# A change to a kernel

A Trainium2 kernel in raw Bass. Each change is traced through the code before it is run; then its result is given, and at the end why.

## The inputs

From the reference program:

~~~python
kernel_name = 'mk_adaln_ffn_d1_seqx_r8_3a8685'
~~~

The reference program's inputs, by name, type and shape:

~~~text
x: float32 [32, 32, 512]
itok_B_0_23: int32 [32]
L0_cond_W: float32 [512, 512]
L0_cond_b: float32 [512]
L0_cond_lora_As: float32 [32, 512, 16]
L0_cond_lora_Bs: float32 [32, 16, 512]
L0_ffn_router_w: float32 [512, 16]
L0_ffn_router_b: float32 [16]
L0_ffn_router_bias: float32 [16]
L0_ffn_ew1: float32 [16, 512, 128]
L0_ffn_eb1: float32 [16, 128]
L0_ffn_ew2: float32 [16, 512, 128]
L0_ffn_eb2: float32 [16, 128]
L0_ffn_ew3: float32 [16, 128, 512]
L0_ffn_eb3: float32 [16, 512]
L0_ffn_sw1: float32 [512, 256]
L0_ffn_sb1: float32 [256]
L0_ffn_sw2: float32 [512, 256]
L0_ffn_sb2: float32 [256]
L0_ffn_sw3: float32 [256, 512]
L0_ffn_sb3: float32 [512]
~~~

## The kernel

This version passes the check below. Parts that the changes do not touch are left out, as marked.

~~~python
from contextlib import ExitStack
import concourse.bass as bass
from concourse import mybir
F32 = mybir.dt.float32
F32R = mybir.dt.float32r
I32 = mybir.dt.int32
U32 = mybir.dt.uint32
BF16 = mybir.dt.bfloat16
ALU = mybir.AluOpType
ACT = mybir.ActivationFunctionType
AX = mybir.AxisListType
P = 128
SEQS, SEQ_LEN, DIM = 32, 32, 512
T = SEQS * SEQ_LEN
TILES = T // P
KC = DIM // P
SLOTS, RANK = 32, 16
LORA_SCALE = 32 / RANK
SEQ_PER_GROUP = P // RANK
COLS, QUARTER = 32, P // 32
GROUPS_L = SEQS * RANK // P
GT = T // GROUPS_L
E, INTER, SHARED = 16, 128, 256
GROUPS, PER_GROUP, LIM, K = 4, 4, 2, 2
PAIRS = 4
TOP = 8
BLOCKS = (K * T + E * (P - 1)) // P
FULL = K * T // P
BPAD = 32
W12 = KC * 2 * INTER
IC = SHARED // P
HALF = T // 2
XCHUNKS = GROUPS_L + 1
WARM_UP = 10
LOW_ON_PE = (5, 6, 7)
STACK = 96
BIG = 3.0e38
UNROLL = 4
AHEAD = UNROLL + 2
XT_RING = 4
EXPERTS_PER_LOAD = 4
ARENA_KIB = 180
LOOP_END = BLOCKS - BLOCKS % UNROLL
DRAINED = BLOCKS - LOOP_END
Y_RING = UNROLL
LOOP_AT, LEFT_AT, LOW_AT = range(BPAD, BPAD + 3)
STORED_AT = BPAD + 4
LOW_STORED_AT = STORED_AT + TILES // 2 * Y_RING
LOW_BLOCKS = (K * T - T) // P
UPPER_W12 = E // 2 * W12
STAGES = TILES // 2 + 1
assert E // 2 == TILES == 2 * GROUPS_L
assert K <= LIM and 2 * PAIRS == TILES and P == 1 << 7
assert LOOP_END == 28 and DRAINED == UNROLL - 1 == 3 and FULL % UNROLL == 0
def program(nc, x, xT, seq_slot, condWT, cond_b, lora, router_w, router_b, router_bias,
            w12, b12, w3, b3s, sw12, sb12, sw3, out):
    xt_rows = nc.dram_tensor("xt_rows", (T, DIM), F32, kind="Internal").ap()
    y_rows = nc.dram_tensor("y_rows", (K * T + BLOCKS * P, DIM), F32, kind="Internal").ap()
    with ExitStack() as ctx:
        def sb(name, shape, dt=F32):
            return ctx.enter_context(nc.sbuf_tensor(name, shape, dt))
        def sem(name):
            return ctx.enter_context(nc.semaphore(name))
        bank = [ctx.enter_context(nc.psum_tensor(f"bank{i}", [P, 512], F32)) for i in range(8)]
        rw_raw = sb("rw_raw", [P, KC, E])
        rw_split = sb("rw_split", [P, KC, 2, E], F32R)
        b3s_raw = sb("b3s_raw", [STACK, DIM])
        b3s_split = sb("b3s_split", [STACK, DIM], F32R)
        condb_sb = sb("condb_sb", [P, DIM])
        rbias_sb = sb("rbias_sb", [P, E])
        sb12_sb = sb("sb12_sb", [P, 2, IC])
        b12_sb = sb("b12_sb", [P, E * 2])
        b12_now = sb("b12_now", [P, 2, 2])
# ... lines 74 to 84 left out
        def at(kib, name, shape, dt=F32):
            return nc.alloc_sbuf_tensor_at(name, shape, dt, offset=arena_at + kib * 1024)
        xT_split = [(at(32 + 8 * g, f"xT_h{g}", [P, 2, KC, P], F32R), at(36 + 8 * g, f"xT_l{g}", [P, 2, KC, P], F32R))
                    for g in range(GROUPS_L)]
# ... lines 89 to 91 left out
        condW_split = at(64, "condW_h", [P, KC, DIM], F32R), at(72, "condW_l", [P, KC, DIM], F32R)
# ... lines 93 to 100 left out
        x_sb = at(112, "x_sb", [P, TILES, DIM])
# ... lines 102 to 107 left out
        sw3_split = at(148, "sw3_h", [P, IC, DIM], F32R), at(144, "sw3_l", [P, IC, DIM], F32R)
# ... lines 109 to 116 left out
        hsT_split = at(152, "hsT_h", [P, IC, T], F32R), at(160, "hsT_l", [P, IC, T], F32R)
# ... lines 118 to 129 left out
        cols = sb("cols", [P, BPAD])
# ... lines 131 to 134 left out
        both = sb("both", [P, E])
# ... lines 136 to 147 left out
        val = sb("val", [P, K, TILES])
# ... lines 149 to 153 left out
        gateT = sb("gateT", [STACK, T], F32R)
# ... lines 155 to 192 left out
        sw12_in, experts_in = sem("sw12_in"), sem("experts_in")
        lora_in = [sem(f"lora_in{g}") for g in range(GROUPS_L)]
        condW_hi, condW_done, rw_hi, rw_done = sem("condW_hi"), sem("condW_done"), sem("rw_hi"), sem("rw_done")
        xT_hi, xT_done, sw12_hi, sw12_done = sem("xT_hi"), sem("xT_done"), sem("sw12_hi"), sem("sw12_done")
        loraA_copied, both_ready, xt_whole, loraB_hi, loraB_done = (
            sem("loraA_copied"), sem("both_ready"), sem("xt_whole"), sem("loraB_hi"), sem("loraB_done"))
# ... lines 199 to 206 left out
        logits_done, shifted, exp_done, dve_step = sem("logits_done"), sem("shifted"), sem("exp_done"), sem("dve_step")
# ... lines 208 to 221 left out
            sem("w12_ready"))
        b12_ready = sem("b12_ready")
        y_done, y_copied = sem("y_done"), sem("y_copied")
        y_scattered = [sem(f"y_scattered{s}") for s in range(Y_RING)]
        shared_done = sem("shared_done")
        diag_ready = sem("diag_ready")
        low_in = sem("low_in")
        high_in = [sem(f"high_in{n}") for n in range(TILES // 2)]
        acc_done, out_stored = sem("acc_done"), sem("out_stored")
        def xT_place(g):
            return xT_raw2 if g == 2 else xT_raw[:, g % 3]
        def xt_place(i):
            return xt_ring[i % XT_RING // 2][:, i % 2, :]
        def y_place(s):
            return y_ring[s % Y_RING // 2][:, s % 2, :]
        def stored(eng, at, least):
            return [eng.value_load(eid[0:1, at + s:at + s + 1], min_val=16 * least // Y_RING,
                                   max_val=16 * -(-BLOCKS // Y_RING)) for s in range(Y_RING)]
        def cond_bank(i):
            return bank[(0, 1, 7)[i % 3]]
        def hidden_bank(u, m):
            return bank[((7, 0), (2, 3), (1, 5), (7, 6))[u][m]]
        def gate_bank(s):
            return bank[2 + s % 2]
        def up_bank(s):
            return bank[(7, 4)[s % 2]]
        def shared_bank(i):
            return bank[(7, 0, 1, 2, 3, 4, 5, 6)[i]]
        def low_tiles(first, i, n=1):
            return low_sb[:, bass.ds(first + i * DIM, n * DIM)]
        def low_at(eng):
            return eng.value_load(eid[0:1, LOW_AT:LOW_AT + 1], min_val=0, max_val=UPPER_W12)
        def last_group(eng):
            return eng.value_load(eid[0:1, LOOP_AT:LOOP_AT + 1], min_val=FULL - UNROLL, max_val=LOOP_END - UNROLL)
        def blocks_left(eng):
            return eng.value_load(eid[0:1, LEFT_AT:LEFT_AT + 1], min_val=0, max_val=DRAINED)
        def each_group(eng, first, top, group):
            with eng.Fori(first, FULL, UNROLL) as b:
                group(b)
            with eng.If(top >= FULL):
                with eng.Fori(FULL, LOOP_END, UNROLL) as b:
                    with eng.If(b < top + UNROLL):
                        group(b)
        def drained(eng, left, drain):
            for n in range(1, DRAINED + 1):
                with eng.If(left == n):
                    drain(n)
        def load_experts(eng, first, last, w_sb, w):
            n, width = min(EXPERTS_PER_LOAD, last - first), w.shape[-1]
            for e in range(first, last, n):
                eng.dma_start(w_sb[:, e * width:(e + n) * width].rearrange("p (e c) -> p e c", e=n),
                              w[e:e + n].rearrange("e p c -> p e c")).then_inc(experts_in, 16)
        def xT_chunk(c):
            return (0, slice(c, c + 1)) if c < 2 else (c - 1, slice(0, 2))
        block = ctx.enter_context(nc.Block())
        @block.sync
        def _(sp):
            def load_xT(c):
                g, tiles = xT_chunk(c)
                if c == 4:
                    sp.wait_ge(xT_done, 2)
                    sp.wait_ge(lh_done, 1)
                sp.dma_start(xT_place(g)[:, tiles],
                             xT.rearrange("(g i) p k t -> g p i k t", i=2)[g][:, tiles]).then_inc(xT_in[c], 16)
            load_xT(0)
            sp.dma_start(slot_i[:], seq_slot).then_inc(seq_in, 16)
            load_xT(1)
            sp.dma_start(condW_raw[:, 3, :], condWT[3]).then_inc(condW_in[3], 16)
            load_xT(2)
            sp.dma_start(condb_sb[:], cond_b.partition_broadcast(P)).then_inc(small_in, 16)
            sp.dma_start(rw_raw[:], router_w).then_inc(small_in, 16)
            sp.dma_start(rb_col[:], router_b).then_inc(small_in, 16)
            sp.dma_start(rbias_sb[:], router_bias.partition_broadcast(P)).then_inc(small_in, 16)
            sp.dma_start(sb12_sb[:], sb12).then_inc(small_in, 16)
            sp.dma_start(b12_sb[:], b12).then_inc(small_in, 16)
            sp.dma_start(b3s_raw[:], b3s).then_inc(b3s_in, 16)
            load_xT(3)
            sp.wait_ge(condW_done, KC)
            sp.dma_start(sw12_raw[:], sw12).then_inc(sw12_in, 16)
            sp.dma_start(sw3_raw[:], sw3).then_inc(sw3_in, 16)
            load_xT(4)
            for i in range(TILES):
                sp.wait_ge(xt_ready, i + 1)
                sp.dma_start(xt_rows[i * P:(i + 1) * P, :], xt_place(i)).then_inc(xt_stored[i % XT_RING], 16)
                if i % 2 == 1:
                    sp.wait_ge(cond_done, i + 1)
                    load_experts(sp, E // 2 + i - 1, E // 2 + i + 1, w12_sb, w12)
            sp.wait_ge(sw12_done, 2)
            sp.wait_ge(xT_done, XCHUNKS)
            load_experts(sp, 0, E, w3_sb, w3)
            sp.wait_ge(sh_up_done, 2 * IC)
            sp.wait_ge(low_known, 1)
            first = low_at(sp)
            low_counts = stored(sp, LOW_STORED_AT, LOW_BLOCKS)
            counts = [stored(sp, STORED_AT + n * Y_RING, LOW_BLOCKS) for n in range(TILES // 2)]
            for i in range(TILES):
                sp.wait_ge(y_copied, UNROLL + i)
                sp.dma_start(x_sb[:, i, :], x[i * P:(i + 1) * P, :]).then_inc(x_in, 16)
            by_tile = y_rows[0:K * T, :].rearrange("(k i p) d -> k p i d", k=K, p=P)
            for s in range(Y_RING):
                sp.wait_ge(y_scattered[s], low_counts[s])
                sp.sem_inc(low_stored, 1)
            sp.wait_ge(low_stored, Y_RING)
            for n in range(TILES // 2):
                sp.dma_start(low_tiles(first, 2 * n, 2).rearrange("p (i d) -> p i d", i=2), by_tile[0][:, 2 * n:2 * n + 2]
                             ).then_inc(low_in, 16)
            for n in range(TILES // 2):
                for s in range(Y_RING):
                    sp.wait_ge(y_scattered[s], counts[n][s])
                    sp.sem_inc(rows_stored[n], 1)
                sp.wait_ge(rows_stored[n], Y_RING)
                sp.dma_start(low_tiles(first, TILES + 2 * n, 2).rearrange("p (i d) -> p i d", i=2),
                             by_tile[1][:, 2 * n:2 * n + 2]).then_inc(high_in[n], 16)
            for n in range(TILES):
                sp.wait_ge(acc_done, n + 1)
                sp.dma_start(out[n * P:(n + 1) * P, :], x_sb[:, n, :]).then_inc(out_stored, 16)
            sp.wait_ge(out_stored, 16 * TILES)
        @block.gpsimd
        def _(pool):
            pool.iota(part_i[:], pattern=[[0, 1]], base=0, channel_multiplier=1).then_inc(consts_ready, 1)
            pool.iota(cols_i[:], pattern=[[1, P]], base=0, channel_multiplier=0).then_inc(consts_ready, 1)
            pool.iota(slot_no_i[:], pattern=[[P, BPAD]], base=0, channel_multiplier=1).then_inc(consts_ready, 1)
            pool.memset(ident[:], 0.0).then_inc(pool_step, 1)
            pool.memset(lmask[:], LORA_SCALE).then_inc(pool_step, 1)
            pool.memset(ones[:], 1.0).then_inc(pool_step, 1)
            pool.memset(tri16[:], 1.0).then_inc(pool_step, 1)
            pool.memset(tmp[:], 0.0).then_inc(pool_step, 1)
            pool.wait_ge(pool_step, 5)
            pool.affine_select(out=ident[:], in_=ident[:], compare_op=ALU.not_equal, fill=1.0, base=0,
                               pattern=[[-1, P]], channel_multiplier=1).then_inc(consts_ready, 1)
            pool.affine_select(out=lmask[:], in_=lmask[:], compare_op=ALU.is_ge, fill=0.0, base=0,
                               pattern=[[-RANK, SEQ_PER_GROUP], [0, SEQ_LEN]],
                               channel_multiplier=1).then_inc(pool_step, 1)
            pool.wait_ge(pool_step, 6)
            pool.affine_select(out=lmask[:], in_=lmask[:], compare_op=ALU.is_ge, fill=0.0, base=RANK - 1,
# ... lines 357 to 360 left out
            def gather_lora(g):
                if g >= 2:
                    pool.wait_ge(loraA_turned, g - 1)
                    pool.wait_ge(loraB_done, g - 1)
                pool.indirect_dma_start(lora_raw[:, g % 2, :], None, lora,
                                        bass.IndirectOffsetOnAxis(ap=lora_row[:, g:g + 1], axis=0)).then_inc(lora_in[g], 16)
            pool.wait_ge(lora_row_ready, 1)
            gather_lora(0)
# ... lines 369 to 387 left out
            def gather(b):
                if b >= 4:
                    pool.wait_ge(xg_turned, b - 3)
                pool.indirect_dma_start(xg_sb[:, b % 4, :], None, xt_rows,
                                        bass.IndirectOffsetOnAxis(ap=slot_tok[:, b:b + 1], axis=0)
                                        ).then_inc(gathered[b % 4], 16)
            def scatter(b):
                pool.wait_ge(y_copied, b + 1)
                pool.indirect_dma_start(y_rows, bass.IndirectOffsetOnAxis(ap=slot_row[:, b:b + 1], axis=0),
                                        y_place(b), None).then_inc(y_scattered[b % Y_RING], 16)
            def group(g):
                for b in range(g * UNROLL, (g + 1) * UNROLL):
                    if b + AHEAD < BPAD:
                        gather(b + AHEAD)
                    scatter(b)
# ... lines 403 to 420 left out
        def _(act):
            def hi_xT(c):
                g, tiles = xT_chunk(c)
                act.wait_ge(xT_in[c], 16)
                act.copy(xT_split[g][0][:, tiles], xT_place(g)[:, tiles]).then_inc(xT_hi, 1)
            def hi_condW(k):
                act.wait_ge(condW_in[k], 16)
                act.copy(condW_split[0][:, k, :], condW_raw[:, k, :]).then_inc(condW_hi, 1)
            def hi_lora(g):
                act.wait_ge(loraA_turned, g + 1)
                if g >= 1:
                    act.wait_ge(lh_done, g)
                act.copy(loraA_sb[:], bank[5][:].rearrange("p (k r) -> p k r", k=KC)).then_inc(loraA_copied, 1)
                if g >= 2:
                    act.wait_ge(cond_done, 2 * g - 2)
                act.copy(loraB_split[0][:, g % 2], lora_raw[:, g % 2, DIM:2 * DIM]).then_inc(loraB_hi, 1)
            def hi_lhT(g):
                act.wait_ge(lh_masked, g + 1)
                if g >= 1:
                    act.wait_ge(cond_done, 2 * g)
                act.copy(lhT_split[0][:, 0:P], lhT_sb[:, 0:P]).then_inc(lhT_hi, 1)
            def hi_xtT(i):
                act.wait_ge(xt_turned, i + 1)
                n, t = i * P // HALF, i * P % HALF
                if i >= 2:
                    act.wait_ge(lgT_done, i // 2)
                    act.wait_ge(xtT_done, i - 1)
                act.copy(xtT_whole[i % 2][:], bank[2 + i % 2][:].rearrange("p (k t) -> p k t", k=KC)).then_inc(xt_whole, 1)
                act.wait_ge(xt_whole, i + 1)
                act.copy(xtT_split[n][0][:, :, t:t + P], xtT_whole[i % 2][:]).then_inc(xtT_hi, 1)
            def exps(q):
                tiles = slice(2 * q, 2 * q + 2)
                act.wait_ge(shifted, q + 1)
                act.activation(ex[:, tiles], lgs[:, tiles], ACT.Exp).then_inc(exp_done, 1)
            def copy_lgT(q):
                act.wait_ge(lgT_done, q + 1)
                act.activation(lgT[:], bank[6][:, 0:2 * P], ACT.Identity, bias=rb_col[:, 0:1]).then_inc(lgT_copied, 1)
# ... lines 458 to 460 left out
            act.wait_ge(xT_in[0], 16)
            act.copy(xT_split[0][0][:, 0, 0:KC // 2], xT_raw[:, 0, 0, 0:KC // 2]).then_inc(first_hi, 1)
            act.copy(xT_split[0][0][:, 0, KC // 2:], xT_raw[:, 0, 0, KC // 2:]).then_inc(xT_hi, 1)
            hi_condW(1)
            hi_xT(1)
# ... lines 466 to 493 left out
            def gate_silu(u):
                act.wait_ge(sh_gate_done, u + 1)
                if u >= 2:
                    act.wait_ge(sh_hidden, u - 1)
                act.activation(sg_sb[:, u % 2, :], hidden_bank(u, 0)[:], ACT.Silu,
                               bias=sb12_sb[:, 0, u % IC:u % IC + 1]).then_inc(sh_silu, 1)
            def hi_hs(u):
                act.wait_ge(sh_hidden, u + 1)
                n, c = u // IC, u % IC
                act.copy(hsT_split[0][:, c, n * HALF:(n + 1) * HALF], hsT_sb[:, c, n * HALF:(n + 1) * HALF]).then_inc(hs_hi, 1)
            gate_silu(0)
            gate_silu(1)
# ... lines 506 to 513 left out
            act.wait_ge(sw3_in, 16)
            act.copy(sw3_split[0][:], sw3_raw[:]).then_inc(sw3_hi, 1)
            act.wait_ge(b3s_in, 16)
            act.copy(b3s_split[:], b3s_raw[:]).then_inc(b3s_hi, 1)
            def copy_xgT(b, s):
                act.wait_ge(xg_turned, b + 1)
                act.copy(xgT_sb[:, s % 2], bank[s % 2][:].rearrange("p (k t) -> p k t", k=KC)).then_inc(xgT_copied, 1)
            def expert_of(b):
                return act.value_load(eid[0:1, bass.ds(b, 1)], min_val=0, max_val=E - 1)
            def take_w12(b, s, e):
                if not (isinstance(b, int) and b < 2):
                    act.wait_ge(up_half, b - 1)
                act.copy(w12_now[:, s % 2, :], w12_sb[:, bass.ds(e * W12, W12)]).then_inc(w12_ready, 1)
            def take_b12(b, s, e):
                if not (isinstance(b, int) and b < 2):
                    act.wait_ge(h_ready, b - 1)
                act.copy(b12_now[:, s % 2, :], b12_sb[:, bass.ds(2 * e, 2)]).then_inc(b12_ready, 1)
            def silu(b, s):
                act.wait_ge(b12_ready, b + 1)
                act.wait_ge(gate_half, b + 1)
                act.activation(glT_sb[:, s % 2, :], gate_bank(s)[:, 0:P], ACT.Silu, bias=b12_now[:, s % 2, 0:1]
                               ).then_inc(act_ready, 1)
            def steps(b, s):
                e = expert_of(b + 2)
                copy_xgT(b + 2, s + 2)
                take_w12(b + 2, s + 2, e)
                silu(b + 1, s + 1)
                take_b12(b + 2, s + 2, e)
            act.wait_ge(eid_ready, 1)
            act.wait_ge(experts_in, 16 * ((E + E // 2) // EXPERTS_PER_LOAD + E // 2 // 2))
            act.wait_ge(sh_up_done, IC)
            e = expert_of(0)
            take_w12(0, 0, e)
# ... lines 547 to 550 left out
            take_b12(1, 1, e)
            act.wait_ge(sh_up_done, 2 * IC)
            copy_xgT(0, 0)
            copy_xgT(1, 1)
            for n in range(2):
                act.wait_ge(gateT_done, n + 1)
                act.copy(gateT[:, n * 512:(n + 1) * 512], bank[4 + n][0:STACK, :]).then_inc(gateT_copied, 1)
            silu(0, 0)
            hi_hs(2)
            hi_hs(3)
            top = last_group(act)
            left = blocks_left(act)
            def group(b):
                for s in range(UNROLL):
                    steps(b + s, s)
            def drain(n):
                for s in range(n):
                    if s + 2 < n:
                        e = expert_of(top + (UNROLL + s + 2))
                        copy_xgT(top + (UNROLL + s + 2), s + 2)
                        take_w12(top + (UNROLL + s + 2), s + 2, e)
                    if s + 1 < n:
                        silu(top + (UNROLL + s + 1), s + 1)
                    if s + 2 < n:
                        take_b12(top + (UNROLL + s + 2), s + 2, e)
            each_group(act, 0, top, group)
            drained(act, left, drain)
            for n, i in enumerate(LOW_ON_PE):
                act.activation(diag[:, n, :], ident[:], ACT.Copy, scale=val[:, 0, i:i + 1]).then_inc(diag_ready, 1)
        @block.vector
        def _(dve):
            made = [0]
            def then(ins):
                made[0] += 1
                ins.then_inc(dve_step, 1)
                dve.wait_ge(dve_step, made[0])
            def over_tiles(ap, n=TILES):
                return ap.unsqueeze(1).to_broadcast([P, n, E])
            def over_experts(ap, n=TILES):
                return ap.unsqueeze(2).to_broadcast([P, n, E])
            dve.memset(lhT_sb[:, 0:P], 0.0).then_inc(zeros_ready, 1)
            dve.wait_ge(consts_ready, 3)
            then(dve.tensor_scalar(part16_i[:], part_i[:], RANK - 1, None, ALU.bitwise_and))
            then(dve.tensor_copy(part16[:], part16_i[:]))
            dve.wait_ge(seq_in, 16)
            then(dve.tensor_copy(slot_f[:], slot_i[:]))
            then(dve.tensor_scalar(slot_f2[:], slot_f[:], float(RANK), None, ALU.mult))
            dve.tensor_scalar(lora_row[:], slot_f2[:], part16[:, 0:1], None, ALU.add).then_inc(lora_row_ready, 1)
            def rest(lo, whole, hi, made_sem):
                dve.tensor_tensor(lo, whole, hi.bitcast(F32), ALU.subtract).then_inc(made_sem, 1)
            def lo_condW(k):
                dve.wait_ge(condW_hi, k + 1)
                rest(condW_split[1][:, k, :], condW_raw[:, k, :], condW_split[0][:, k, :], condW_done)
            def lo_xT(c):
                g, tiles = xT_chunk(c)
                hi, lo = xT_split[g]
                dve.wait_ge(xT_hi, c + 1)
                rest(lo[:, tiles], xT_place(g)[:, tiles], hi[:, tiles], xT_done)
            def lo_lora(g):
                dve.wait_ge(loraB_hi, g + 1)
                rest(loraB_split[1][:, g % 2], lora_raw[:, g % 2, DIM:2 * DIM], loraB_split[0][:, g % 2], loraB_done)
            def mask_lh(g):
                dve.wait_ge(lh_done, g + 1)
                halves = "p (h t) -> p h t"
                dve.tensor_tensor(lhT_sb[:, 0:P].rearrange(halves, h=2),
                                  bank[4][:, 0:P // 2].unsqueeze(1).to_broadcast([P, 2, P // 2]),
                                  lmask[:, 0:QUARTER].rearrange("p q r -> p (q r)").rearrange(halves, h=2), ALU.mult
                                  ).then_inc(lh_masked, 1)
                dve.wait_ge(lhT_hi, g + 1)
                rest(lhT_split[1][:, 0:P], lhT_sb[:, 0:P], lhT_split[0][:, 0:P], lhT_done)
            def add_cond(i):
                dve.wait_ge(cond_done, i + 1)
                if i >= XT_RING:
                    dve.wait_ge(xt_stored[i % XT_RING], 16 * (i // XT_RING))
                dve.tensor_tensor(xt_place(i), cond_bank(i)[:], condb_sb[:], ALU.add).then_inc(xt_ready, 1)
            def lo_xtT(i):
                dve.wait_ge(xtT_hi, i + 1)
                n, t = i * P // HALF, i * P % HALF
                rest(xtT_split[n][1][:, :, t:t + P], xtT_whole[i % 2][:], xtT_split[n][0][:, :, t:t + P], xtT_done)
            lg = bank[6][:, 2 * P:3 * P].rearrange("p (i e) -> p i e", e=E)
            def shift_logits(q):
                tiles = slice(2 * q, 2 * q + 2)
                dve.wait_ge(logits_done, q + 1)
                then(dve.tensor_reduce(red[:, tiles], lg[:, tiles], AX.X, ALU.max))
                dve.tensor_tensor(lgs[:, tiles], lg[:, tiles], over_experts(red[:, tiles], 2), ALU.subtract).then_inc(shifted, 1)
# ... lines 636 to 658 left out
            rest(xT_split[0][1][:, 0, 0:KC // 2], xT_raw[:, 0, 0, 0:KC // 2], xT_split[0][0][:, 0, 0:KC // 2], first_done)
            dve.wait_ge(xT_hi, 1)
            rest(xT_split[0][1][:, 0, KC // 2:], xT_raw[:, 0, 0, KC // 2:], xT_split[0][0][:, 0, KC // 2:], xT_done)
            lo_condW(1)
# ... lines 663 to 705 left out
            def hidden(u):
                dve.wait_ge(sh_up_done, u + 1)
                dve.wait_ge(sh_silu, u + 1)
                n, c = u // IC, u % IC
                dve.scalar_tensor_tensor(out=hsT_sb[:, c, n * HALF:(n + 1) * HALF], in0=hidden_bank(u, 1)[:],
                                         scalar=sb12_sb[:, 1, c:c + 1], in1=sg_sb[:, u % 2, :],
                                         op0=ALU.add, op1=ALU.mult).then_inc(sh_hidden, 1)
            dve.wait_ge(consts_ready, 8)
            choose(PAIRS - 2)
# ... lines 715 to 731 left out
            NJ = K * TILES
# ... lines 733 to 773 left out
            LAST, LOW = TILES // 2 - 1, TILES // 2
# ... lines 775 to 790 left out
            def times_up(b, s):
                dve.wait_ge(up_half, b + 1)
                dve.wait_ge(act_ready, b + 1)
                dve.scalar_tensor_tensor(out=hT_sb[:, s % 2, :], in0=up_bank(s)[:, 0:P], scalar=b12_now[:, s % 2, 1:2],
                                         in1=glT_sb[:, s % 2, :], op0=ALU.add, op1=ALU.mult).then_inc(h_ready, 1)
            def copy_y(b, s):
                dve.wait_ge(y_done, b + 1)
                if not (isinstance(b, int) and b < Y_RING):
                    dve.wait_ge(y_scattered[s % Y_RING], (b - s % Y_RING) * (16 // Y_RING))
                dve.tensor_copy(y_place(s), bank[5 + s % 2][:]).then_inc(y_copied, 1)
            times_up(0, 0)
            def rest_hs(u):
                dve.wait_ge(hs_hi, u + 1)
                n, c = u // IC, u % IC
                unit = (slice(None), c, slice(n * HALF, (n + 1) * HALF))
                rest(hsT_split[1][unit], hsT_sb[unit], hsT_split[0][unit], hs_done)
            def rest_sw3(c):
                dve.wait_ge(sw3_hi, 1)
                rest(sw3_split[1][:, c, :], sw3_raw[:, c, :], sw3_split[0][:, c, :], sw3_done)
            def rest_b3s():
                dve.wait_ge(b3s_hi, 1)
                dve.tensor_tensor(b3s_split[32:64, :], b3s_raw[32:64, :], b3s_split[32:64, :].bitcast(F32), ALU.subtract
                                  ).then_inc(b3s_done, 1)
            for b in range(2 * UNROLL):
# ... lines 815 to 827 left out
                if b == 6:
                    first = low_at(dve)
            def group(b):
                for s in range(UNROLL):
                    times_up(b + (s + 1), s + 1)
                    copy_y(b + s, s)
            def drain(n):
                for s in range(n):
                    if s + 1 < n:
                        times_up(top + (UNROLL + s + 1), s + 1)
                    copy_y(top + (UNROLL + s), s)
            each_group(dve, 2 * UNROLL, top, group)
            drained(dve, left, drain)
            dve.wait_ge(x_in, 16 * TILES)
            added = {}
            def add(i, ins):
                made[0] += 1
                added[i] = made[0]
                ins.then_inc(dve_step, 1)
            def add_low(i):
                add(i, dve.scalar_tensor_tensor(out=x_sb[:, i, :], in0=low_tiles(first, i), scalar=val[:, 0, i:i + 1],
                                                in1=x_sb[:, i, :], op0=ALU.mult, op1=ALU.add))
            def add_high(i):
                dve.wait_ge(high_in[i // 2], 16)
                if i in added:
                    dve.wait_ge(dve_step, added[i])
                add(i, dve.scalar_tensor_tensor(out=x_sb[:, i, :], in0=low_tiles(first, TILES + i), scalar=val[:, 1, i:i + 1],
                                                in1=x_sb[:, i, :], op0=ALU.mult, op1=ALU.add))
            def add_shared(i):
                dve.wait_ge(shared_done, i + 1)
                dve.wait_ge(dve_step, added[i])
                dve.tensor_tensor(x_sb[:, i, :], x_sb[:, i, :], shared_bank(i)[:], ALU.add).then_inc(acc_done, 1)
            dve.wait_ge(low_in, 16 * TILES // 2)
            add_low(0)
            add_low(1)
            add_high(0)
            add_high(1)
            add_shared(0)
            add_low(2)
            add_shared(1)
            add_high(2)
            add_low(3)
            add_shared(2)
            add_high(3)
            add_low(4)
            add_shared(3)
            add_high(4)
            add_high(5)
            add_shared(4)
            add_high(6)
            add_shared(5)
            add_high(7)
            add_shared(6)
            add_shared(7)
        @block.tensor
        def _(pe):
            def product(out, a, b, start, stop):
                for n, (p, q) in enumerate(((0, 0), (0, 1), (1, 0))):
                    mm = pe.matmul(out, a[p], b[q], start=(start and n == 0), stop=(stop and n == 2))
                return mm
            def xT_tile(k, i):
                return [part[:, i % 2, k, :] for part in xT_split[i // 2]]
            def cond_w_first():
                w_hi, w_lo = (part[:, 0, :] for part in condW_split)
                x_hi, x_lo = xT_tile(0, 0)
                pe.wait_ge(condW_hi, 1)
                pe.wait_ge(first_hi, 1)
                pe.matmul(cond_bank(0)[:], x_hi, w_hi, start=True, stop=False)
                pe.wait_ge(condW_done, 1)
                pe.matmul(cond_bank(0)[:], x_hi, w_lo, start=False, stop=False)
                pe.wait_ge(first_done, 1)
                pe.matmul(cond_bank(0)[:], x_lo, w_hi, start=False, stop=False)
            def cond_w(i, first, last):
                if i == 0 and first == KC // 2:
                    pe.wait_ge(xT_done, 1)
                if first == 0:
                    pe.wait_ge(xT_done, i + 1 if i < 2 else i // 2 + 2)
                    if i >= 3:
                        pe.wait_ge(xt_ready, i - 2)
                for k in range(first, last):
                    if i == 0:
                        pe.wait_ge(condW_done, k + 1)
                    product(cond_bank(i)[:], xT_tile(k, i), [part[:, k, :] for part in condW_split],
                            start=(k == 0), stop=False)
            def turn_lora(g):
                pe.wait_ge(lora_in[g], 16)
                for k in range(KC):
                    mm = pe.transpose(bank[5][:, k * P:(k + 1) * P], lora_raw[:, g % 2, k * P:(k + 1) * P], ident[:])
                mm.then_inc(loraA_turned, 1)
            def lora_h(g):
                pe.wait_ge(loraA_copied, g + 1)
                if g == 0:
                    pe.wait_ge(xT_in[0], 16)
                pe.wait_ge(xT_in[g + 1], 16)
                for k in range(KC):
                    for c in range(QUARTER):
                        cols, t = slice(c * COLS, (c + 1) * COLS), c % 2 * P // 2
                        mm = pe.matmul(bank[4][cols, 0:P // 2], loraA_sb[:, k, cols],
                                       xT_place(g)[:, c // 2, k, t:t + P // 2], start=(k == 0), stop=(k == KC - 1))
                mm.then_inc(lh_done, 1)
            def cond_lora(g):
                pe.wait_ge(lhT_done, g + 1)
                pe.wait_ge(loraB_done, g + 1)
                for n, (p, q) in enumerate(((0, 0), (0, 1), (1, 0))):
                    for i in range(2 * g, 2 * g + 2):
                        rows = slice(i % 2 * P // 2, (i % 2 + 1) * P // 2)
                        mm = pe.matmul(cond_bank(i)[:], lhT_split[p][rows, 0:P], loraB_split[q][rows, g % 2, :],
                                       start=False, stop=(n == 2))
                        if n == 2:
                            mm.then_inc(cond_done, 1)
            def turn_xt(i):
                pe.wait_ge(xt_ready, i + 1)
                if i >= 2:
                    pe.wait_ge(xt_whole, i - 1)
                for k in range(KC):
                    mm = pe.transpose(bank[2 + i % 2][:, k * P:(k + 1) * P], xt_place(i)[:, k * P:(k + 1) * P], ident[:])
                mm.then_inc(xt_turned, 1)
            def logits_turned(q):
                pe.wait_ge(xt_whole, 2 * q + 2)
                if q >= 1:
                    pe.wait_ge(shifted, q)
                for i in range(2):
                    for k in range(KC):
                        mm = pe.matmul(bank[6][k * COLS:(k + 1) * COLS, i * P:(i + 1) * P],
                                       rw_split[:, k].rearrange("p m e -> p (m e)").bitcast(F32), xtT_whole[i][:, k, :],
                                       start=True, stop=True)
                mm.then_inc(lgT_done, 1)
            def logits(q):
                if q == 0:
                    pe.wait_ge(both_ready, 1)
                pe.wait_ge(lgT_copied, q + 1)
                for i in range(2 * q, 2 * q + 2):
                    mm = pe.matmul(bank[6][:, 2 * P + i * E:2 * P + (i + 1) * E], lgT[:, (i % 2) * P:(i % 2 + 1) * P],
                                   both[:], start=True, stop=True)
                mm.then_inc(logits_done, 1)
            def shared_up(u, parts=(0, 1), first=0, last=KC):
                n, c = u // IC, u % IC
                if first == 0:
                    pe.wait_ge(xtT_done, (n + 1) * TILES // 2)
                if u == 3 and first == 0 and parts[0] == 0:
                    pe.wait_ge(sh_hidden, 1)
                for m in parts:
                    if u == 3 and m == 1:
                        pe.wait_ge(slot_tok_ready, 1)
                    for k in range(first, last):
                        mm = product(hidden_bank(u, m)[:], [part[:, m, k, c * P:(c + 1) * P] for part in sw12_split],
                                     [part[:, k, :] for part in xtT_split[n]], start=(k == 0), stop=(k == KC - 1))
                    if last == KC:
                        mm.then_inc((sh_gate_done, sh_up_done)[m], 1)
            pe.wait_ge(zeros_ready, 1)
            for _ in range(WARM_UP):
                pe.matmul(bank[7][:, 0:P], lhT_sb[:, 0:P], lhT_sb[:, 0:P], start=True, stop=True)
            cond_w_first()
            cond_w(0, 1, KC // 2)
            cond_w(1, 0, KC // 2)
            cond_w(0, KC // 2, KC)
            cond_w(1, KC // 2, KC)
            pe.wait_ge(consts_ready, 4)
            turn_lora(0)
            cond_w(2, 0, KC // 2)
            lora_h(0)
            for i in range(TILES):
                g = i // 2 + 1
                if i == 0:
                    cond_w(2, KC // 2, KC)
                if i % 2 == 0:
                    cond_lora(i // 2)
                if 0 < i < TILES - 2:
                    cond_w(i + 2, KC // 2, KC)
                if i == TILES - 2:
                    pe.wait_ge(sw12_done, 2)
                if i >= TILES - 2:
                    shared_up(0, (0,), (i - TILES + 2) * KC // 2, (i - TILES + 3) * KC // 2)
                if i % 2 == 0 and i >= 2:
                    logits_turned((i - 2) // 2)
                if i % 2 == 0 and g < GROUPS_L:
                    turn_lora(g)
                if i % 2 == 1 and g < GROUPS_L:
                    lora_h(g)
                turn_xt(i)
                if i + 3 < TILES:
                    cond_w(i + 3, 0, KC // 2)
                if i == 1:
                    pe.wait_ge(rw_done, 1)
                if i % 2 == 0 and i >= 2:
                    logits((i - 2) // 2)
            shared_up(0, (1,), 0, KC // 2)
# ... lines 1015 to 1024 left out
            mm.then_inc(counts_done, 1)
            pe.matmul(bank[4][:, 0:P], upper_b[:], chosen[:].rearrange("p i e -> p (i e)"), start=True, stop=False)
            for i in range(TILES - 1):
                n = TILES - 1 - i
                mm = pe.matmul(bank[4][:, (i + 1) * E:P], ones_b[:], chosen[:, i, :].unsqueeze(1).to_broadcast([P, n, E]),
                               start=False, stop=(i == TILES - 2))
            mm.then_inc(ranks_done, 1)
            shared_up(1, (1,))
# ... lines 1033 to 1044 left out
            def turn_xg(b, s):
                pe.wait_ge(gathered[s % 4], ((b - s % 4) + 4) * 4)
                for k in range(KC):
                    mm = pe.transpose(bank[s % 2][:, k * P:(k + 1) * P], xg_sb[:, s % 4, k * P:(k + 1) * P], ident[:])
                mm.then_inc(xg_turned, 1)
            def expert_of(b):
                return pe.value_load(eid[0:1, bass.ds(b, 1)], min_val=0, max_val=E - 1)
            def up(b, s):
                pe.wait_ge(xgT_copied, b + 1)
                pe.wait_ge(w12_ready, b + 1)
                if isinstance(b, int) and b == 0:
                    pe.wait_ge(sh_silu, 4)
                if isinstance(b, int) and b == 1:
                    pe.wait_ge(gateT_copied, 1)
                for m, (half, half_done) in enumerate(((gate_bank(s), gate_half), (up_bank(s), up_half))):
                    for k in range(KC):
                        mm = pe.matmul(half[:, 0:P], w12_now[:, s % 2, (2 * k + m) * INTER:(2 * k + m + 1) * INTER],
                                       xgT_sb[:, s % 2, k, :], start=(k == 0), stop=(k == KC - 1))
                    mm.then_inc(half_done, 1)
            def down(b, s):
                e = expert_of(b)
                pe.wait_ge(h_ready, b + 1)
                if isinstance(b, int) and b < 2:
                    pe.wait_ge((gateT_copied, sh_hidden)[b], (2, 4)[b])
                else:
                    pe.wait_ge(y_copied, b - 1)
                pe.matmul(bank[5 + s % 2][:], hT_sb[:, s % 2, :], w3_sb[:, bass.ds(e * DIM, DIM)],
                          start=True, stop=True).then_inc(y_done, 1)
            def steps(b, s):
                turn_xg(b + 2, s + 2)
                up(b + 1, s + 1)
                down(b, s)
# ... lines 1077 to 1088 left out
            for b in range(UNROLL):
# ... lines 1090 to 1094 left out
                if b == 2:
                    pe.wait_ge(low_known, 1)
                    first = low_at(pe)
            def group(b):
                for s in range(UNROLL):
                    steps(b + s, s)
            def drain(n):
                for s in range(n):
                    b = top + (UNROLL + s)
                    if s + 2 < n:
                        turn_xg(b + 2, s + 2)
                    if s + 1 < n:
                        up(b + 1, s + 1)
                    down(b, s)
            each_group(pe, UNROLL, top, group)
            drained(pe, left, drain)
            pe.wait_ge(xgT_copied, top + (UNROLL + 2))
            pe.sem_inc(ahead_read, 1)
            pe.wait_ge(h_ready, top + (UNROLL + 1))
            pe.sem_inc(ahead_read, 1)
            pe.wait_ge(ahead_read, 2)
            pe.wait_ge(sw3_done, IC)
            pe.wait_ge(hs_done, 2 * IC)
            pe.wait_ge(b3s_done, 1)
            for i in range(TILES):
                if shared_bank(i) in (bank[5], bank[6]):
                    pe.wait_ge(acc_done, 1)
                for c in range(IC):
                    product(shared_bank(i)[:], [part[:, c, i * P:(i + 1) * P] for part in hsT_split],
                            [part[:, c, :] for part in sw3_split], start=(c == 0), stop=False)
                mm = pe.matmul(shared_bank(i)[:], gateT[:, i * P:(i + 1) * P], b3s_split[:], start=False,
                               stop=(i not in LOW_ON_PE))
                if i in LOW_ON_PE:
                    n = LOW_ON_PE.index(i)
                    pe.wait_ge(diag_ready, n + 1)
                    pe.wait_ge(low_in, 16 * TILES // 2)
                    mm = pe.matmul(shared_bank(i)[:], diag[:, n, :], low_tiles(first, i), start=False, stop=True)
                mm.then_inc(shared_done, 1)
def kernel(x, itok_B_0_23, L0_cond_W, L0_cond_b, L0_cond_lora_As, L0_cond_lora_Bs, L0_ffn_router_w,
           L0_ffn_router_b, L0_ffn_router_bias, L0_ffn_ew1, L0_ffn_eb1, L0_ffn_ew2, L0_ffn_eb2, L0_ffn_ew3,
           L0_ffn_eb3, L0_ffn_sw1, L0_ffn_sb1, L0_ffn_sw2, L0_ffn_sb2, L0_ffn_sw3, L0_ffn_sb3):
    import numpy as np
    import concourse.bacc as bacc
    from concourse.bass_utils import run_bass_kernel_spmd
    def chunks(w):
        w = np.asarray(w)
        return w.reshape(-1, P, w.shape[-1]).transpose(1, 0, 2)
    xf = np.asarray(x).reshape(T, DIM)
    w12 = np.concatenate([np.asarray(L0_ffn_ew1), np.asarray(L0_ffn_ew2)], axis=-1)
    w12 = w12.reshape(E, KC, P, 2 * INTER).transpose(0, 2, 1, 3).reshape(E, P, W12)
    b3s = np.concatenate([np.asarray(L0_ffn_eb3), np.asarray(L0_ffn_sb3)[None]], axis=0)
    b3s = np.tile(np.pad(b3s, ((0, 32 - E - 1), (0, 0))), (3, 1))
    laid = {
        "x": xf,
        "xT": xf.reshape(TILES, P, KC, P).transpose(0, 3, 2, 1),
        "seq_slot": np.repeat(np.asarray(itok_B_0_23), RANK).reshape(GROUPS_L, P).T,
        "condWT": np.asarray(L0_cond_W).T.reshape(KC, P, DIM),
        "cond_b": np.asarray(L0_cond_b),
        "lora": np.concatenate([np.asarray(L0_cond_lora_As).transpose(0, 2, 1),
                                np.asarray(L0_cond_lora_Bs)], axis=-1).reshape(SLOTS * RANK, 2 * DIM),
        "router_w": chunks(L0_ffn_router_w),
        "router_b": np.concatenate([np.asarray(L0_ffn_router_b), np.zeros(P - E, np.float32)])[:, None],
        "router_bias": np.asarray(L0_ffn_router_bias),
        "w12": w12,
        "b12": np.stack([np.asarray(L0_ffn_eb1).T, np.asarray(L0_ffn_eb2).T], axis=-1).reshape(P, 2 * E),
        "w3": np.asarray(L0_ffn_ew3),
        "b3s": b3s,
        "sw12": np.stack([chunks(L0_ffn_sw1), chunks(L0_ffn_sw2)], axis=1),
        "sb12": np.stack([np.asarray(L0_ffn_sb1).reshape(IC, P).T, np.asarray(L0_ffn_sb2).reshape(IC, P).T], axis=1),
        "sw3": chunks(L0_ffn_sw3),
    }
    nc = bacc.Bacc("TRN2", target_bir_lowering=False, num_devices=1)
    arrays, args = {}, []
    for name, a in laid.items():
        a = np.ascontiguousarray(a)
        arrays[f"in_{name}"] = a
        args.append(nc.dram_tensor(f"in_{name}", a.shape, mybir.dt.from_np(a.dtype), kind="ExternalInput").ap())
    args.append(nc.dram_tensor("out_0", (T, DIM), F32, kind="ExternalOutput").ap())
    program(nc, *args)
    r = run_bass_kernel_spmd(nc, [arrays], core_ids=[0])
    return r.results[0]["out_0"].reshape(SEQS, SEQ_LEN, DIM)
~~~

## The check

Each version is built for the chip and then run in the instruction-level simulator with its race detector on. The run must end, and the outputs must be finite and agree with the reference within bounds. A version can fail by a data race, a semaphore race, a deadlock, NaN or inf, wrong values, a read of memory that it has not written, or a refusal by the build. The simulator fills memory that was never written with NaN and refuses most reads of bytes that still belong to an earlier tile.

## Change 1, to the kernel above

~~~diff
--- before.py
+++ after.py
@@ -32,7 +32,8 @@
 HALF = T // 2
 XCHUNKS = GROUPS_L + 1
 WARM_UP = 10
-LOW_ON_PE = (5, 6, 7)
+LOW_ON_PE = (5, 6)
+HALVES = (slice(0, DIM // 2), slice(DIM // 2, DIM))
 STACK = 96
 BIG = 3.0e38
 UNROLL = 4
@@ -237,6 +238,8 @@
         def stored(eng, at, least):
             return [eng.value_load(eid[0:1, at + s:at + s + 1], min_val=16 * least // Y_RING,
                                    max_val=16 * -(-BLOCKS // Y_RING)) for s in range(Y_RING)]
+        def sums(i):
+            return x_sb[:, i, :]
         def cond_bank(i):
             return bank[(0, 1, 7)[i % 3]]
         def hidden_bank(u, m):
@@ -295,6 +298,7 @@
             sp.dma_start(sb12_sb[:], sb12).then_inc(small_in, 16)
             sp.dma_start(b12_sb[:], b12).then_inc(small_in, 16)
             sp.dma_start(b3s_raw[:], b3s).then_inc(b3s_in, 16)
+            sp.wait_ge(lora_in[0], 16)
             load_xT(3)
             sp.wait_ge(condW_done, KC)
             sp.dma_start(sw12_raw[:], sw12).then_inc(sw12_in, 16)
@@ -332,10 +336,7 @@
                 sp.wait_ge(rows_stored[n], Y_RING)
                 sp.dma_start(low_tiles(first, TILES + 2 * n, 2).rearrange("p (i d) -> p i d", i=2),
                              by_tile[1][:, 2 * n:2 * n + 2]).then_inc(high_in[n], 16)
-            for n in range(TILES):
-                sp.wait_ge(acc_done, n + 1)
-                sp.dma_start(out[n * P:(n + 1) * P, :], x_sb[:, n, :]).then_inc(out_stored, 16)
-            sp.wait_ge(out_stored, 16 * TILES)
+            sp.wait_ge(out_stored, 16 * (TILES + 1))
         @block.gpsimd
         def _(pool):
             pool.iota(part_i[:], pattern=[[0, 1]], base=0, channel_multiplier=1).then_inc(consts_ready, 1)
@@ -577,6 +578,12 @@
             drained(act, left, drain)
             for n, i in enumerate(LOW_ON_PE):
                 act.activation(diag[:, n, :], ident[:], ACT.Copy, scale=val[:, 0, i:i + 1]).then_inc(diag_ready, 1)
+            for n in range(TILES - 1):
+                act.wait_ge(acc_done, n + 1)
+                act.dma_start(out[n * P:(n + 1) * P, :], sums(n)).then_inc(out_stored, 16)
+            for h, cols in enumerate(HALVES):
+                act.wait_ge(acc_done, TILES + h)
+                act.dma_start(out[T - P:T, cols], sums(TILES - 1)[:, cols]).then_inc(out_stored, 16)
         @block.vector
         def _(dve):
             made = [0]
@@ -845,18 +852,18 @@
                 added[i] = made[0]
                 ins.then_inc(dve_step, 1)
             def add_low(i):
-                add(i, dve.scalar_tensor_tensor(out=x_sb[:, i, :], in0=low_tiles(first, i), scalar=val[:, 0, i:i + 1],
-                                                in1=x_sb[:, i, :], op0=ALU.mult, op1=ALU.add))
+                add(i, dve.scalar_tensor_tensor(out=sums(i), in0=low_tiles(first, i), scalar=val[:, 0, i:i + 1],
+                                                in1=sums(i), op0=ALU.mult, op1=ALU.add))
             def add_high(i):
                 dve.wait_ge(high_in[i // 2], 16)
                 if i in added:
                     dve.wait_ge(dve_step, added[i])
-                add(i, dve.scalar_tensor_tensor(out=x_sb[:, i, :], in0=low_tiles(first, TILES + i), scalar=val[:, 1, i:i + 1],
-                                                in1=x_sb[:, i, :], op0=ALU.mult, op1=ALU.add))
-            def add_shared(i):
-                dve.wait_ge(shared_done, i + 1)
+                add(i, dve.scalar_tensor_tensor(out=sums(i), in0=low_tiles(first, TILES + i), scalar=val[:, 1, i:i + 1],
+                                                in1=sums(i), op0=ALU.mult, op1=ALU.add))
+            def add_shared(i, where=slice(0, DIM), half=0):
+                dve.wait_ge(shared_done, i + 1 + half)
                 dve.wait_ge(dve_step, added[i])
-                dve.tensor_tensor(x_sb[:, i, :], x_sb[:, i, :], shared_bank(i)[:], ALU.add).then_inc(acc_done, 1)
+                dve.tensor_tensor(sums(i)[:, where], sums(i)[:, where], shared_bank(i)[:, where], ALU.add).then_inc(acc_done, 1)
             dve.wait_ge(low_in, 16 * TILES // 2)
             add_low(0)
             add_low(1)
@@ -872,13 +879,15 @@
             add_low(4)
             add_shared(3)
             add_high(4)
+            add_low(7)
+            add_shared(4)
             add_high(5)
-            add_shared(4)
-            add_high(6)
             add_shared(5)
             add_high(7)
+            add_high(6)
             add_shared(6)
-            add_shared(7)
+            for h, half in enumerate(HALVES):
+                add_shared(TILES - 1, half, h)
         @block.tensor
         def _(pe):
             def product(out, a, b, start, stop):
@@ -897,6 +906,16 @@
                 pe.matmul(cond_bank(0)[:], x_hi, w_lo, start=False, stop=False)
                 pe.wait_ge(first_done, 1)
                 pe.matmul(cond_bank(0)[:], x_lo, w_hi, start=False, stop=False)
+            def cond_w_second():
+                x_hi, x_lo = ([part[:, 1, k, :] for k in range(KC // 2)] for part in xT_split[0])
+                w_hi, w_lo = ([part[:, k, :] for k in range(KC // 2)] for part in condW_split)
+                pe.wait_ge(xT_hi, 2)
+                for k in range(KC // 2):
+                    pe.matmul(cond_bank(1)[:], x_hi[k], w_hi[k], start=(k == 0), stop=False)
+                    pe.matmul(cond_bank(1)[:], x_hi[k], w_lo[k], start=False, stop=False)
+                pe.wait_ge(xT_done, 2)
+                for k in range(KC // 2):
+                    pe.matmul(cond_bank(1)[:], x_lo[k], w_hi[k], start=False, stop=False)
             def cond_w(i, first, last):
                 if i == 0 and first == KC // 2:
                     pe.wait_ge(xT_done, 1)
@@ -979,7 +998,7 @@
                 pe.matmul(bank[7][:, 0:P], lhT_sb[:, 0:P], lhT_sb[:, 0:P], start=True, stop=True)
             cond_w_first()
             cond_w(0, 1, KC // 2)
-            cond_w(1, 0, KC // 2)
+            cond_w_second()
             cond_w(0, KC // 2, KC)
             cond_w(1, KC // 2, KC)
             pe.wait_ge(consts_ready, 4)
@@ -1116,20 +1135,26 @@
             pe.wait_ge(sw3_done, IC)
             pe.wait_ge(hs_done, 2 * IC)
             pe.wait_ge(b3s_done, 1)
-            for i in range(TILES):
+            def shared_down(i, cols, fresh=True):
+                for c in range(IC):
+                    product(shared_bank(i)[:, cols], [part[:, c, i * P:(i + 1) * P] for part in hsT_split],
+                            [part[:, c, cols] for part in sw3_split], start=(fresh and c == 0), stop=False)
+            def expert_bias(i, cols, last=True):
+                return pe.matmul(shared_bank(i)[:, cols], gateT[:, i * P:(i + 1) * P], b3s_split[:, cols], start=False, stop=last)
+            for i in range(TILES - 1):
                 if shared_bank(i) in (bank[5], bank[6]):
                     pe.wait_ge(acc_done, 1)
-                for c in range(IC):
-                    product(shared_bank(i)[:], [part[:, c, i * P:(i + 1) * P] for part in hsT_split],
-                            [part[:, c, :] for part in sw3_split], start=(c == 0), stop=False)
-                mm = pe.matmul(shared_bank(i)[:], gateT[:, i * P:(i + 1) * P], b3s_split[:], start=False,
-                               stop=(i not in LOW_ON_PE))
+                shared_down(i, slice(0, DIM))
+                mm = expert_bias(i, slice(0, DIM), last=(i not in LOW_ON_PE))
                 if i in LOW_ON_PE:
                     n = LOW_ON_PE.index(i)
                     pe.wait_ge(diag_ready, n + 1)
                     pe.wait_ge(low_in, 16 * TILES // 2)
                     mm = pe.matmul(shared_bank(i)[:], diag[:, n, :], low_tiles(first, i), start=False, stop=True)
                 mm.then_inc(shared_done, 1)
+            for cols in HALVES:
+                shared_down(TILES - 1, cols)
+                expert_bias(TILES - 1, cols).then_inc(shared_done, 1)
 def kernel(x, itok_B_0_23, L0_cond_W, L0_cond_b, L0_cond_lora_As, L0_cond_lora_Bs, L0_ffn_router_w,
            L0_ffn_router_b, L0_ffn_router_bias, L0_ffn_ew1, L0_ffn_eb1, L0_ffn_ew2, L0_ffn_eb2, L0_ffn_ew3,
            L0_ffn_eb3, L0_ffn_sw1, L0_ffn_sb1, L0_ffn_sw2, L0_ffn_sb2, L0_ffn_sw3, L0_ffn_sb3):
~~~

### Trace

1. Hunks in order.
- Constants: `LOW_ON_PE` drops tile 7; `HALVES` is (0:256, 256:512).
- `sums(i)` names `x_sb[:, i, :]`.
- sync: `sp.wait_ge(lora_in[0], 16)` is added before `load_xT(3)`; the eight output stores go; the final wait becomes `16 * (TILES + 1)`.
- scalar: seven full output stores and two half stores, waiting on `acc_done`, incrementing `out_stored`.
- vector: `add_shared` gains `where` and `half`; `add_low(7)` is added, the tail is reordered, and tile 7 is added in two halves.
- tensor, early: `cond_w_second()` replaces `cond_w(1, 0, KC // 2)`; it touches bank 0, `xT_hi`, `xT_done`.
- tensor, end: `shared_down` and `expert_bias`; tiles 0 to 6 stay whole, and tile 7 runs in two column halves of `shared_bank(7)`.

2. Can the new sync wait close a cycle? `lora_in[0]` is raised by `gather_lora(0)`, which waits for `lora_row_ready`. The vector engine raises that after `consts_ready` 3 and `seq_in` 16. The load `slot_i[:]` that raises `seq_in` stands second on the sync queue, before the new wait, and the three iotas depend on nothing. `gather_lora(0)` itself takes no `g >= 2` wait. The wait is met.

3. Does `cond_w_second` read unwritten operands? `x_hi[k]` is `part[:, 1, k, :]` for k = 0, 1, which is tile 1, chunk 1. `hi_xT(1)` raises `xT_hi` from 1 to 2 after the chunk 0 copy on the same engine, so `pe.wait_ge(xT_hi, 2)` covers it. Both weight parts for k = 0, 1 are covered by `condW_done` 1 in `cond_w_first` and `condW_done` 2 in `cond_w(0, 1, KC // 2)`, earlier on the same queue. The low part of tile 1 is read after `xT_done` 2. The products are x_hi w_hi, x_hi w_lo, x_lo w_hi for both k, the same six terms as before.

4. Accumulation in step 3: `cond_bank(1)` is bank 0, and only the first matmul has `start`. `cond_bank(0)` is bank 1, so the open group of tile 0 is in another bank. `cond_w(1, KC // 2, KC)` then continues without `start`. The sum is intact.

5. Do the output stores count correctly? Seven stores plus two make 9 × 16 = 144, and sync waits for 16 × 9 = 144. `acc_done` rises in vector order 0, 1, 2, 3, 4, 5, 6, 7a, 7b, giving 1 to 9. Store n waits n + 1 (1 to 7); the halves wait 8 and 9. Each store therefore follows its own add. The destination `out[T - P:T, cols]` covers rows 896 to 1023, both halves of 512 columns.

6. Could the scalar queue block its own producers? The `diag_ready` increments, now two, precede the stores. PE asks `diag_ready` 1 and 2 for n = 0, 1, which is exactly what is supplied. PE's `acc_done` 1 comes from `add_shared(0)`, which needs only tile 0 in bank 7. No cycle appears.

7. Is each tile's low and high contribution added once? `add_low` runs for 0, 1, 2, 3, 4, 7; PE adds 5 and 6 through `diag`. `add_high` runs for 0, 1, 2, 3, 4, 5, 7, 6. `add_high(7)` finds `added[7]` from `add_low(7)` and waits for it on `dve_step`; both halves of `add_shared(7)` wait for the later count. Tiles 5 and 6 have a single prior add. All eight are complete.

8. What about names? In the scalar and tensor functions `cols` becomes a local through `for h, cols in enumerate(HALVES)` and `for cols in HALVES`. The SBUF tensor `cols` of the outer scope would then be unreachable there. The printed lines of those two functions do not read it, `lora_h` binds its own, and the helpers take it as a parameter. Lines of both functions are partly left out, so nothing more is claimed.

9. Which bank holds tile 7? `shared_bank(7)` is `bank[(7, 0, 1, 2, 3, 4, 5, 6)[7]]`, bank 6. Both `shared_bank(i)[:, 0:256]` and `[:, 256:512]` lie in this one 2 KiB bank, over all 128 partitions. The dropped `acc_done` test for bank 6 is not missed: tile 6 is in bank 5, and its `pe.wait_ge(acc_done, 1)` precedes tile 7 on the same queue.

10. Does the second `start=True` spoil the first half? The Trainium skill's PSUM page says such a matmul clears written bits over the whole bank and the quadrants, not data. The first half has already received its six products and bias, and none follows, so its values remain. The second half overwrites its own columns and then accumulates. The numbers are right.

11. Who reads bank 6 meanwhile? PE runs `expert_bias(7, 0:256).then_inc(shared_done, 1)`, making `shared_done` 8, and goes straight into `shared_down(7, 256:512)`: six matmuls and a bias matmul into bank 6. The vector side waits `shared_done` 8 for half 0 and then executes `tensor_tensor` with `shared_bank(7)[:, 0:256]` as an input. `shared_done` 9 is awaited only for half 1.

12. Does any line hold PE back until the vector read ends? Between the halves PE has no wait at all; `acc_done` is asked for only at value 1, long met. Nor does `dve_step` order it, since that counts vector work alone. The vector read of half 0 and the PE writes of half 1 are therefore unordered in either direction.

13. Do disjoint columns make this harmless? The Trainium skill's PSUM page says a TensorE write and a VectorE access to the same bank and quadrant collide even at disjoint columns, without arbitration, and asks for guarding by bank and quadrant. All four quadrants of bank 6 are shared here. Tiles 0 to 6 each have a bank of their own, read only after their last matmul, so this exposure belongs to tile 7 only.

14. Weighing. The stores, counts, sums and early matmuls close. The remaining fault is the unordered PE write of bank 6 columns 256:512 against the vector read of columns 0:256. Actual overlap depends on how far the vector engine has got, but the missing order is present on every schedule, so the race detector is expected to report a PSUM bank conflict. The main doubt is whether it judges by bank or by bytes.

Verdict before the run: it fails with a data race (chance of passing: 21 in 100).

### Result

The version failed with a data race.

~~~text
PsumBankConflict: PSUM bank conflict (core 0): DVE READ(bank6) and the earlier PE WRITE(bank6) both use PSUM bank 6, partitions 0-31, and nothing orders them: the earlier instruction is PE instruction #717 and engine DVE is only synchronized with PE instructions through #710.
Prior Instruction I-3589 :  PE Matmult out=[dt.float32@bank6_set+256:[[512, 128], [1, 256]]] in=[dt.float32r@b3s_split_set+256:[[512, 96], [1, 256]], dt.float32r@gateT_set+896:[[1024, 96], [1, 128]]] start_tensor_calc=False stop_tensor_calc=True tile_size=(128, 128) tile_position=(0, 0)  update:S[shared_done]++1
Current Instruction I-2235 : DVE TensorTensor wait:S[dve_step]>=110 out=[dt.float32@x_sb_77_set+3584:[[4096, 128], [1, 256]]] in=[dt.float32@x_sb_77_set+3584:[[4096, 128], [1, 256]], dt.float32@bank6_set:[[512, 128], [1, 256]]] op=AluOpType.add  update:S[acc_done]++1
~~~

## Trying a fix

Steps 11 to 13 found this fault. PE #717 is the second half's `expert_bias`, seven matmuls after #710, the first half's, whose increment DVE awaited. DVE reads `bank6_set` columns 0 to 255. Moving the second half to bank 7 keeps the overlap, which an added PE wait would lose.

~~~diff
--- before.py
+++ after.py
@@ -249,6 +249,6 @@
         def up_bank(s):
             return bank[(7, 4)[s % 2]]
-        def shared_bank(i):
-            return bank[(7, 0, 1, 2, 3, 4, 5, 6)[i]]
+        def shared_bank(i, half=0):
+            return bank[(7, 0, 1, 2, 3, 4, 5, 6)[(i + half) % TILES]]
         def low_tiles(first, i, n=1):
             return low_sb[:, bass.ds(first + i * DIM, n * DIM)]
@@ -864,5 +864,6 @@
                 dve.wait_ge(shared_done, i + 1 + half)
                 dve.wait_ge(dve_step, added[i])
-                dve.tensor_tensor(sums(i)[:, where], sums(i)[:, where], shared_bank(i)[:, where], ALU.add).then_inc(acc_done, 1)
+                dve.tensor_tensor(sums(i)[:, where], sums(i)[:, where], shared_bank(i, half)[:, where], ALU.add
+                                  ).then_inc(acc_done, 1)
             dve.wait_ge(low_in, 16 * TILES // 2)
             add_low(0)
@@ -1136,10 +1137,11 @@
             pe.wait_ge(hs_done, 2 * IC)
             pe.wait_ge(b3s_done, 1)
-            def shared_down(i, cols, fresh=True):
+            def shared_down(i, cols, fresh=True, half=0):
                 for c in range(IC):
-                    product(shared_bank(i)[:, cols], [part[:, c, i * P:(i + 1) * P] for part in hsT_split],
+                    product(shared_bank(i, half)[:, cols], [part[:, c, i * P:(i + 1) * P] for part in hsT_split],
                             [part[:, c, cols] for part in sw3_split], start=(fresh and c == 0), stop=False)
-            def expert_bias(i, cols, last=True):
-                return pe.matmul(shared_bank(i)[:, cols], gateT[:, i * P:(i + 1) * P], b3s_split[:, cols], start=False, stop=last)
+            def expert_bias(i, cols, last=True, half=0):
+                return pe.matmul(shared_bank(i, half)[:, cols], gateT[:, i * P:(i + 1) * P], b3s_split[:, cols],
+                                 start=False, stop=last)
             for i in range(TILES - 1):
                 if shared_bank(i) in (bank[5], bank[6]):
@@ -1153,7 +1155,7 @@
                     mm = pe.matmul(shared_bank(i)[:], diag[:, n, :], low_tiles(first, i), start=False, stop=True)
                 mm.then_inc(shared_done, 1)
-            for cols in HALVES:
-                shared_down(TILES - 1, cols)
-                expert_bias(TILES - 1, cols).then_inc(shared_done, 1)
+            for h, cols in enumerate(HALVES):
+                shared_down(TILES - 1, cols, half=h)
+                expert_bias(TILES - 1, cols, half=h).then_inc(shared_done, 1)
 def kernel(x, itok_B_0_23, L0_cond_W, L0_cond_b, L0_cond_lora_As, L0_cond_lora_Bs, L0_ffn_router_w,
            L0_ffn_router_b, L0_ffn_router_bias, L0_ffn_ew1, L0_ffn_eb1, L0_ffn_ew2, L0_ffn_eb2, L0_ffn_ew3,
~~~

The second half now starts its own group in bank 7, while the vector engine reads the first half from bank 6. Reusing bank 7 needs `add_shared(0)` finished; PE already waits for `acc_done` 1 before tile 6. Semaphore counts and matmul terms stay unchanged. The new risk is a mismatch between writer and reader banks, but both use `shared_bank(i, half)`. A later fault hidden by the conflict remains possible, though none is visible. Chance of passing: 93 in 100.

The patched version passed the check.

The run confirms that the two halves are no longer in conflict in bank 6 and that no second fault shows; the patched version was not run on a chip. The patch cures the fault: the second half uses bank 7 behind a wait that PE already had. No wait is added and no part of the change is given up. A PE wait for `acc_done` 8 between the halves would also order them, but would lose the overlap.

## Why change 1 failed

PE writes the second half of tile 7 into bank 6, and no wait orders those writes against the vector read of the first half in the same bank. The rule is the message's "nothing orders them", taken per bank. The Trainium skill's PSUM page agrees: guard by bank and quadrant, because disjoint columns still collide. Before the change tile 7 was one group, read after its last matmul.

On a chip an actual overlap would harm: the page gives `PSUM_COLLISION` and wrong data read. Whether the two overlap in time there was not run.

The trace in hindsight. The verdict was right; steps 11 and 12 decided it, with step 13 supplying the bank rule.

Steps 1 and 4 are false: "it touches bank 0" and "`cond_bank(1)` is bank 0". By `bank[(0, 1, 7)[i % 3]]`, tile 0 is in bank 0 and tile 1 in bank 1. The groups stay in separate banks.

Step 6 is false in "needs only tile 0 in bank 7". `add_shared(0)` also waits for `dve_step` from `add_high(0)`, which waits for `high_in[0]` 16, and it queues behind `low_in` 64 and `x_in` 128.

Step 8 rests partly on left-out lines. The result settles step 14's doubt: for two engines in PSUM the detector judges by bank and quadrant, not bytes.

To carry over. When a change splits one PSUM tile's matmul group into column halves so that a reader can start early, check that the halves lie in different banks, or that the next half's matmuls wait for the read.
